# Issue order of the id-broadcast matmuls on the tensor engine, relative to the one-hot table selection

A Trainium2 kernel in raw Bass, reviewed for correctness before it was run.

## The reference

~~~python
import numpy as np
import jax
import jax.numpy as jnp
def _softmax(x, axis=-1):
    return jax.nn.softmax(x, axis=axis)
def _gelu(x):
    return jax.nn.gelu(x, approximate=True)
def _silu(x):
    return jax.nn.silu(x)
def _sigmoid(x):
    return jax.nn.sigmoid(x)
def _layernorm(x, axis=-1, eps=1e-05):
    m = jnp.mean(x, axis=axis, keepdims=True)
    v = jnp.var(x, axis=axis, keepdims=True)
    return (x - m) / jnp.sqrt(v + eps)
def _scatter_add(tgt, idx, src, axis=0):
    return tgt.at[idx].add(src)
def _segment_sum(src, seg, n):
    return jax.ops.segment_sum(src, seg, n)
kernel_name = 'mk_dlrm_tower_d1_rec_r8_11a2b3'
def setup_inputs(seed: int=0):
    np.random.seed(seed)
    _w = jnp.asarray
    def _rec_inputs():
        import jax
        import jax.numpy as jnp
        _tk = jax.random.key(seed)
        ids = jnp.stack([jax.random.randint(jax.random.fold_in(_tk, 200 + f), (512,), 0, v, jnp.int32) for f, v in enumerate([1000, 1250, 1000, 12500, 1000, 1000, 1250, 1000, 12500, 125000, 1000, 1000, 12500, 1000, 1250, 1000, 1250, 1000, 1000, 12500, 12500, 1250, 1000, 1000, 1250, 1000])], axis=1)
        tbl_0 = 0.05 * jax.random.normal(jax.random.fold_in(_tk, 500 + 0), (1000, 128), jnp.float32)
        tbl_1 = 0.05 * jax.random.normal(jax.random.fold_in(_tk, 500 + 1), (1250, 128), jnp.float32)
        tbl_2 = 0.05 * jax.random.normal(jax.random.fold_in(_tk, 500 + 2), (1000, 128), jnp.float32)
        tbl_3 = 0.05 * jax.random.normal(jax.random.fold_in(_tk, 500 + 3), (12500, 128), jnp.float32)
        tbl_4 = 0.05 * jax.random.normal(jax.random.fold_in(_tk, 500 + 4), (1000, 128), jnp.float32)
        tbl_5 = 0.05 * jax.random.normal(jax.random.fold_in(_tk, 500 + 5), (1000, 128), jnp.float32)
        tbl_6 = 0.05 * jax.random.normal(jax.random.fold_in(_tk, 500 + 6), (1250, 128), jnp.float32)
        tbl_7 = 0.05 * jax.random.normal(jax.random.fold_in(_tk, 500 + 7), (1000, 128), jnp.float32)
        tbl_8 = 0.05 * jax.random.normal(jax.random.fold_in(_tk, 500 + 8), (12500, 128), jnp.float32)
        tbl_9 = 0.05 * jax.random.normal(jax.random.fold_in(_tk, 500 + 9), (125000, 128), jnp.float32)
        tbl_10 = 0.05 * jax.random.normal(jax.random.fold_in(_tk, 500 + 10), (1000, 128), jnp.float32)
        tbl_11 = 0.05 * jax.random.normal(jax.random.fold_in(_tk, 500 + 11), (1000, 128), jnp.float32)
        tbl_12 = 0.05 * jax.random.normal(jax.random.fold_in(_tk, 500 + 12), (12500, 128), jnp.float32)
        tbl_13 = 0.05 * jax.random.normal(jax.random.fold_in(_tk, 500 + 13), (1000, 128), jnp.float32)
        tbl_14 = 0.05 * jax.random.normal(jax.random.fold_in(_tk, 500 + 14), (1250, 128), jnp.float32)
        tbl_15 = 0.05 * jax.random.normal(jax.random.fold_in(_tk, 500 + 15), (1000, 128), jnp.float32)
        tbl_16 = 0.05 * jax.random.normal(jax.random.fold_in(_tk, 500 + 16), (1250, 128), jnp.float32)
        tbl_17 = 0.05 * jax.random.normal(jax.random.fold_in(_tk, 500 + 17), (1000, 128), jnp.float32)
        tbl_18 = 0.05 * jax.random.normal(jax.random.fold_in(_tk, 500 + 18), (1000, 128), jnp.float32)
        tbl_19 = 0.05 * jax.random.normal(jax.random.fold_in(_tk, 500 + 19), (12500, 128), jnp.float32)
        tbl_20 = 0.05 * jax.random.normal(jax.random.fold_in(_tk, 500 + 20), (12500, 128), jnp.float32)
        tbl_21 = 0.05 * jax.random.normal(jax.random.fold_in(_tk, 500 + 21), (1250, 128), jnp.float32)
        tbl_22 = 0.05 * jax.random.normal(jax.random.fold_in(_tk, 500 + 22), (1000, 128), jnp.float32)
        tbl_23 = 0.05 * jax.random.normal(jax.random.fold_in(_tk, 500 + 23), (1000, 128), jnp.float32)
        tbl_24 = 0.05 * jax.random.normal(jax.random.fold_in(_tk, 500 + 24), (1250, 128), jnp.float32)
        tbl_25 = 0.05 * jax.random.normal(jax.random.fold_in(_tk, 500 + 25), (1000, 128), jnp.float32)
        _rk = jax.random.fold_in(_tk, 7)
        r_dense = -0.000520686 + 1.00062 * jax.random.normal(jax.random.fold_in(_rk, 101), (512, 128), jnp.float32)
        W_top1 = 0.0456912 * jax.random.normal(jax.random.fold_in(_tk, 801), (479, 512), jnp.float32)
        W_top2 = 0.0441942 * jax.random.normal(jax.random.fold_in(_tk, 802), (512, 256), jnp.float32)
        W_top3 = 0.0625 * jax.random.normal(jax.random.fold_in(_tk, 803), (256, 1), jnp.float32)
        b_top1 = jnp.zeros((512,), jnp.float32)
        b_top2 = jnp.zeros((256,), jnp.float32)
        return (r_dense, ids, tbl_0, tbl_1, tbl_2, tbl_3, tbl_4, tbl_5, tbl_6, tbl_7, tbl_8, tbl_9, tbl_10, tbl_11, tbl_12, tbl_13, tbl_14, tbl_15, tbl_16, tbl_17, tbl_18, tbl_19, tbl_20, tbl_21, tbl_22, tbl_23, tbl_24, tbl_25, W_top1, b_top1, W_top2, b_top2, W_top3)
    r_dense, ids, tbl_0, tbl_1, tbl_2, tbl_3, tbl_4, tbl_5, tbl_6, tbl_7, tbl_8, tbl_9, tbl_10, tbl_11, tbl_12, tbl_13, tbl_14, tbl_15, tbl_16, tbl_17, tbl_18, tbl_19, tbl_20, tbl_21, tbl_22, tbl_23, tbl_24, tbl_25, W_top1, b_top1, W_top2, b_top2, W_top3 = _rec_inputs()
    def _L0_rec_setup():
        import jax, jax.numpy as jnp
        import numpy as np
        B, NUM_EMBS, D = (2048, 26, 128)
        key = jax.random.key(seed)
        k1, k2 = jax.random.split(key)
        dense = jax.random.normal(k1, (B, D), dtype=jnp.float32)
        embs = jax.random.normal(k2, (B, NUM_EMBS, D), dtype=jnp.float32)
        return {'dense': dense, 'embs': embs}
    _L0_rec_all = _L0_rec_setup()
    _L0_rec_in = {k: v for k, v in _L0_rec_all.items() if k in ()}
    del _L0_rec_all
    return {'r_dense': r_dense, 'ids': ids, 'tbl_0': tbl_0, 'tbl_1': tbl_1, 'tbl_2': tbl_2, 'tbl_3': tbl_3, 'tbl_4': tbl_4, 'tbl_5': tbl_5, 'tbl_6': tbl_6, 'tbl_7': tbl_7, 'tbl_8': tbl_8, 'tbl_9': tbl_9, 'tbl_10': tbl_10, 'tbl_11': tbl_11, 'tbl_12': tbl_12, 'tbl_13': tbl_13, 'tbl_14': tbl_14, 'tbl_15': tbl_15, 'tbl_16': tbl_16, 'tbl_17': tbl_17, 'tbl_18': tbl_18, 'tbl_19': tbl_19, 'tbl_20': tbl_20, 'tbl_21': tbl_21, 'tbl_22': tbl_22, 'tbl_23': tbl_23, 'tbl_24': tbl_24, 'tbl_25': tbl_25, 'W_top1': W_top1, 'b_top1': b_top1, 'W_top2': W_top2, 'b_top2': b_top2, 'W_top3': W_top3}
def reference(r_dense, ids, tbl_0, tbl_1, tbl_2, tbl_3, tbl_4, tbl_5, tbl_6, tbl_7, tbl_8, tbl_9, tbl_10, tbl_11, tbl_12, tbl_13, tbl_14, tbl_15, tbl_16, tbl_17, tbl_18, tbl_19, tbl_20, tbl_21, tbl_22, tbl_23, tbl_24, tbl_25, W_top1, b_top1, W_top2, b_top2, W_top3):
    import jax
    import jax.numpy as jnp
    def _L0_rec_ref(dense, embs):
        import jax, jax.numpy as jnp
        import numpy as np
        B, NUM_EMBS, D = (2048, 26, 128)
        T = jnp.concatenate([dense[:, None, :], embs], axis=1)
        N = T.shape[1]
        Z = jnp.einsum('bnd,bmd->bnm', T, T)
        iu0, iu1 = jnp.triu_indices(N, k=1)
        return Z[:, iu0, iu1]
    e = jnp.stack([tbl_0[ids[:, 0]], tbl_1[ids[:, 1]], tbl_2[ids[:, 2]], tbl_3[ids[:, 3]], tbl_4[ids[:, 4]], tbl_5[ids[:, 5]], tbl_6[ids[:, 6]], tbl_7[ids[:, 7]], tbl_8[ids[:, 8]], tbl_9[ids[:, 9]], tbl_10[ids[:, 10]], tbl_11[ids[:, 11]], tbl_12[ids[:, 12]], tbl_13[ids[:, 13]], tbl_14[ids[:, 14]], tbl_15[ids[:, 15]], tbl_16[ids[:, 16]], tbl_17[ids[:, 17]], tbl_18[ids[:, 18]], tbl_19[ids[:, 19]], tbl_20[ids[:, 20]], tbl_21[ids[:, 21]], tbl_22[ids[:, 22]], tbl_23[ids[:, 23]], tbl_24[ids[:, 24]], tbl_25[ids[:, 25]]], axis=1)
    z = _L0_rec_ref(r_dense, e)
    z = z.reshape(z.shape[0], -1)
    h = jnp.concatenate([z, r_dense], axis=1)
    h = jnp.maximum(h @ W_top1 + b_top1, 0.0)
    h = jnp.maximum(h @ W_top2 + b_top2, 0.0)
    y = h @ W_top3
    return y
_drawn_inputs = setup_inputs
def setup_inputs(seed=0):
    import zlib
    import numpy as np
    out = dict(_drawn_inputs(seed))
    spreads = {'b_top1': (0.0, 0.1), 'b_top2': (0.0, 0.1)}
    factors = {}
    for name, (base, spread) in spreads.items():
        noise = np.random.default_rng([zlib.crc32(name.encode()), seed]).standard_normal(out[name].shape)
        drawn = base * np.exp(spread * noise) if base else spread * noise
        out[name] = jnp.asarray(drawn.astype(out[name].dtype))
    for name, factor in factors.items():
        out[name] = (out[name] * factor).astype(out[name].dtype)
    return out
~~~

## The kernel before

This version passed the check below.

~~~python
from contextlib import ExitStack
import concourse.bass as bass
from concourse import mybir
F32 = mybir.dt.float32
F32R = mybir.dt.float32r
I32 = mybir.dt.int32
ALU = mybir.AluOpType
ACT = mybir.ActivationFunctionType
P = 128
QUAD = 32
SLOTS = 28
ROWS_PER_PART = 8
CHOSEN_FROM = {1: 8, 2: 4, 3: 2}
PACK = [
    (0, 14, [(14, 1, 0), (14, 0, 1)]),
    (0, 7, [(2, 14, 14), (7, 1, 0), (7, 0, 1)]),
    (0, 4, [(4, 7, 7), (4, 1, 0), (3, 0, 1)]),
    (0, 2, [(4, 7, 7), (2, 1, 0), (2, 0, 1)]),
    (0, 1, [(4, 7, 7), (2, 2, 2)]),
    (4, 5, [(4, 7, 7), (2, 0, 1)]),
    (5, 6, [(4, 7, 7)]),
]
def pack_order():
    order = []
    for n0, m0, dims in PACK:
        at = [(n0, m0)]
        for count, dn, dm in dims:
            at = [(n + i * dn, m + i * dm) for n, m in at for i in range(count)]
        order += at
    assert sorted(order) == [(n, m) for n in range(SLOTS) for m in range(n + 1, SLOTS)]
    return order
def slot_plan(table_rows):
    fit = [f for f, r in enumerate(table_rows) if r % ROWS_PER_PART == 0 and r // ROWS_PER_PART <= P]
    chosen, start = [], []
    for t, count in sorted(CHOSEN_FROM.items()):
        chosen += fit[len(chosen):len(chosen) + count]
        start += [t] * count
    assert len(chosen) == sum(CHOSEN_FROM.values())
    rest = [f for f in range(len(table_rows)) if f not in chosen]
    slots = [0] + [f + 1 for f in rest + chosen[::-1]]
    return slots, chosen, start
def w1_rows(table_rows, depth):
    slots, _, _ = slot_plan(table_rows)
    nf = len(slots)
    rows = []
    for n, m in pack_order():
        if max(n, m) < nf:
            a, b = sorted((slots[n], slots[m]))
            rows.append(a * (nf - 1) - a * (a - 1) // 2 + b - a - 1)
        else:
            rows.append(0)
    rows += [0] * (-len(rows) % P)
    return rows + [nf * (nf - 1) // 2 + d for d in range(depth)]
def tower_program(nc, r_dense, ids, tables, w1_laid, b_top1, W_top2, b_top2, W_top3, out):
    B, D = r_dense.shape
    NT = len(tables)
    TILES = B // P
    _, K1, H1 = w1_laid.shape
    H2 = W_top2.shape[1]
    M1, M2 = H1 // P, H2 // P
    NP = SLOTS * (SLOTS - 1) // 2
    PK = -(-NP // P)
    slots, chosen, start = slot_plan([t.shape[0] for t in tables])
    NF = len(slots)
    NCH = len(chosen)
    CR = tables[chosen[0]].shape[0] // ROWS_PER_PART
    CHUNKS = ROWS_PER_PART
    LEN = P * SLOTS
    HALF = QUAD // 2
    assert D == P and NF < SLOTS and K1 == PK + 1
    def gathered(t):
        return NF - sum(1 for s in start if s <= t)
    def groups(t):
        return [list(range(a, min(a + 4, gathered(t)))) for a in range(0, gathered(t), 4)]
    STEPS = []
    STEPS.append(("ids",))
    ch = 0
    for q in range(len(groups(0))):
        STEPS.append(("turn", 0, q))
        STEPS.append(("choose", ch))
        ch += 1
    last = TILES - 1
    for t in range(TILES):
        STEPS.append(("products", t))
        after = [("turn", t + 1, q) for q in range(len(groups(t + 1)))] if t < last else []
        todo = len([s for s in start if s <= t + 1]) - ch if t < last else 0
        extra = [("choose", ch + i) for i in range(todo)]
        ch += todo
        if after:
            STEPS.append(after.pop(0))
        STEPS.append(("pack", t))
        if extra:
            STEPS.append(extra.pop(0))
        STEPS.append(("layer1", t))
        if after:
            STEPS.append(after.pop(0))
        STEPS.append(("layer2", t))
        if after:
            STEPS.append(after.pop(0))
        STEPS.append(("layer3", t))
        while after or extra:
            if extra:
                STEPS.append(extra.pop(0))
            if after:
                STEPS.append(after.pop(0))
    items = [s for s in STEPS if s[0] in ("turn", "choose")]
    item_no = {s: i for i, s in enumerate(items)}
    emptied_by, emptied_count = [], []
    n_by = {"dve": 0, "act": 0}
    for i, s in enumerate(items):
        who = "act" if s[0] == "choose" or s[1] > 0 or s[2] % 2 else "dve"
        n_by[who] += 1
        emptied_by.append(who)
        emptied_count.append(n_by[who])
    def items_of(t):
        return [i for i, s in enumerate(items)
                if (s[0] == "turn" and s[1] == t) or (s[0] == "choose" and start[s[1]] <= t)]
    def width(j):
        return (TILES - start[j]) * P
    with ExitStack() as ctx:
        def sb(name, shape, dt=F32):
            return ctx.enter_context(nc.sbuf_tensor("sb_" + name, shape, dt))
        def psum(name, shape):
            return ctx.enter_context(nc.psum_tensor("ps_" + name, shape, F32))
        def sem(name):
            return ctx.enter_context(nc.semaphore(name))
        TABLES_AHEAD = 3
        SPLITS = 2
        ONE_HOTS = 4
        ids_sb = sb("ids", [P, TILES, NT], I32)
        ids_f = sb("ids_f", [P, TILES, NT])
        ids_t = sb("ids_t", [NT, B], F32R)
        pick = sb("pick", [NT, NCH, P], F32R)
        part_no = sb("part_no", [1, P], I32)
        minus_8p = sb("minus_8p", [1, P], F32R)
        ones = sb("ones", [1, B], F32R)
        dense_sb = sb("dense", [P, TILES, D])
        rows = sb("rows", [P, sum(gathered(t) - 1 for t in range(TILES)), D])
        ident = sb("ident", [P, P])
        table = sb("table", [CR, TABLES_AHEAD, CHUNKS, D])
        table_hi = sb("table_hi", [CR, SPLITS, CHUNKS, D], F32R)
        table_lo = sb("table_lo", [CR, SPLITS, CHUNKS, D], F32R)
        one_hot = sb("one_hot", [CR, ONE_HOTS, B], F32R)
        feats = sb("feats", [P, TILES, LEN + 8])
        spread = sb("spread", [P, NF, QUAD])
        packed = sb("packed", [P, PK * P])
        pairs = sb("pairs", [P, 2, PK, P])
        dense_t = sb("dense_t", [P, B])
        w1 = sb("w1", [P, K1, H1])
        w2 = sb("w2", [P, M1, H2])
        w3 = sb("w3", [P, M2])
        b1 = sb("b1", [P, M1])
        b2 = sb("b2", [P, M2])
        h1 = sb("h1", [P, M1, P])
        h2 = sb("h2", [P, M2, P])
        y_sb = sb("y", [1, B])
        turned_ps = psum("turned", [P, 2, 4 * P])
        ids_ps = psum("ids", [P, 2, 4 * P])
        prod_ps = psum("prod", [P, 2 * HALF, QUAD])
        pack_ps = psum("pack", [P, 4, P])
        mlp_ps = psum("mlp", [P, 4, P])
        ids_in = sem("ids_in")
        dense_in = sem("dense_in")
        rows_in = {(t, q): sem(f"rows_in_{t}_{q}") for t in range(TILES) for q in range(len(groups(t)))}
        table_in = [sem(f"table_in_{r}") for r in range(TABLES_AHEAD)]
        weights_in = sem("weights_in")
        bias_in = sem("bias_in")
        ident_zero = sem("ident_zero")
        ident_ready = sem("ident_ready")
        part_no_ready = sem("part_no_ready")
        picks_ready = sem("picks_ready")
        blanks_ready = sem("blanks_ready")
        ids_f_ready = sem("ids_f_ready")
        ids_turned = sem("ids_turned")
        ids_t_ready = sem("ids_t_ready")
        ids_spread = sem("ids_spread")
        hi_ready = sem("hi_ready")
        lo_ready = sem("lo_ready")
        one_hot_ready = sem("one_hot_ready")
        one_hot_used = sem("one_hot_used")
        turned = sem("turned")
        emptied = {"dve": sem("emptied_by_dve"), "act": sem("emptied_by_act")}
        prods_ready = sem("prods_ready")
        spread_ready = sem("spread_ready")
        packed_ready = sem("packed_ready")
        packs_turned = sem("packs_turned")
        pairs_ready = sem("pairs_ready")
        h1_summed = sem("h1_summed")
        h1_ready = sem("h1_ready")
        h2_summed = sem("h2_summed")
        h2_ready = sem("h2_ready")
        y_summed = sem("y_summed")
        y_ready = sem("y_ready")
        out_done = sem("out_done")
        block = ctx.enter_context(nc.Block())
        row_at = {}
        for t in range(TILES):
            for s in range(1, gathered(t)):
                row_at[t, s] = len(row_at)
        def feats_of(t):
            return feats[:, t, 0:LEN].rearrange("p (b s) -> p s b", s=SLOTS)
        def empty(who, copy, wait, step):
            i = item_no[step]
            if emptied_by[i] != who:
                return
            bank = turned_ps[:, i % 2, :]
            if step[0] == "turn":
                _, t, q = step
                wait(turned, len([s for s in items[:i + 1] if s[0] == "turn"]))
                g = groups(t)[q]
                if q == 0:
                    copy(dense_t[:, t * P:(t + 1) * P], bank[:, 0:P])
                done = copy(feats_of(t)[:, g[0]:g[-1] + 1, :],
                            bank[:, 0:len(g) * P].rearrange("p (s b) -> p s b", b=P))
            else:
                j = step[1]
                slot = NF - 1 - j
                wait(one_hot_used, CHUNKS * (j + 1))
                dst = feats[:, start[j]:TILES, 0:LEN].rearrange("p t (b s) -> p t b s", s=SLOTS)[:, :, :, slot]
                done = copy(dst, bank[:, 0:width(j)].rearrange("p (t b) -> p t b", b=P))
            done.then_inc(emptied[who], 1)
        def load_table(q, j):
            src = tables[chosen[j]].rearrange("(p c) d -> p c d", c=ROWS_PER_PART)
            cut = CR // 16 * 16
            for a, b in ((0, cut), (cut, CR)):
                q.dma_start(table[a:b, j % TABLES_AHEAD, :, :], src[a:b]).then_inc(table_in[j % TABLES_AHEAD], 16)
        @block.sync
        def _(sp):
            sp.dma_start(ids_sb[:, :, :], ids.rearrange("(t p) f -> p t f", p=P)).then_inc(ids_in, 16)
            load_table(sp, 0)
            sp.dma_start(dense_sb[:, :, :], r_dense.rearrange("(t p) d -> p t d", p=P)).then_inc(dense_in, 16)
            for j in range(1, TABLES_AHEAD):
                load_table(sp, j)
            sp.dma_start(w1[:, :, :], w1_laid).then_inc(weights_in, 16)
            sp.dma_start(w2[:, :, :], W_top2.rearrange("(c p) n -> p c n", p=P)).then_inc(weights_in, 16)
            sp.dma_start(w3[:, :], W_top3.rearrange("(c p) n -> p (c n)", p=P),
                         allow_slow_non_contiguous=True).then_inc(weights_in, 16)
            sp.dma_start(b1[:, :], b_top1.rearrange("(c p) -> p c", p=P),
                         allow_slow_non_contiguous=True).then_inc(bias_in, 16)
            sp.dma_start(b2[:, :], b_top2.rearrange("(c p) -> p c", p=P),
                         allow_slow_non_contiguous=True).then_inc(bias_in, 16)
            for j in range(TABLES_AHEAD, NCH):
                sp.wait_ge(lo_ready, j - TABLES_AHEAD + 1)
                load_table(sp, j)
            sp.wait_ge(y_ready, TILES)
            sp.dma_start(out.rearrange("b n -> n b"), y_sb[:, :]).then_inc(out_done, 16)
            sp.wait_ge(out_done, 16)
        @block.gpsimd
        def _(pool):
            pool.memset(ident[:, :], 0.0).then_inc(ident_zero, 1)
            pool.iota(part_no[:, :], [[1, P]], base=0, channel_multiplier=0).then_inc(part_no_ready, 1)
            pool.wait_ge(ident_zero, 1)
            pool.affine_select(out=ident[:, :], in_=ident[:, :], compare_op=ALU.not_equal, fill=1.0,
                               base=0, pattern=[[-1, P]], channel_multiplier=1).then_inc(ident_ready, 1)
            pool.wait_ge(ids_in, 16)
            for t in range(TILES):
                for q, group in enumerate(groups(t)):
                    for s in group:
                        if s > 0:
                            f = slots[s] - 1
                            pool.indirect_dma_start(
                                rows[:, row_at[t, s], :], None, tables[f],
                                bass.IndirectOffsetOnAxis(ids_sb[:, t, f:f + 1], 0)).then_inc(rows_in[t, q], 16)
        @block.vector
        def _(dve):
            dve.memset(ones[:, :].bitcast(F32), 1.0).then_inc(blanks_ready, 1)
            dve.memset(feats[:, :, 0:LEN].rearrange("p t (b s) -> p t b s", s=SLOTS)[:, :, :, NF:SLOTS],
                       0.0).then_inc(blanks_ready, 1)
            dve.memset(feats[:, :, LEN:LEN + 8], 0.0).then_inc(blanks_ready, 1)
            dve.memset(packed[:, NP:PK * P], 0.0).then_inc(blanks_ready, 1)
            for step in STEPS:
                if step[0] == "ids":
                    dve.wait_ge(ids_in, 16)
                    dve.tensor_copy(ids_f[:, :, :], ids_sb[:, :, :]).then_inc(ids_f_ready, 1)
                    dve.wait_ge(ids_turned, 1)
                    dve.tensor_copy(ids_t[:, :], ids_ps[0:NT, 0, :]).then_inc(ids_t_ready, 1)
                if step[0] == "choose":
                    j = step[1]
                    dve.wait_ge(hi_ready, j + 1)
                    if j >= SPLITS:
                        dve.wait_ge(one_hot_used, CHUNKS * (j - SPLITS + 1))
                    dve.tensor_tensor(table_lo[:, j % SPLITS, :, :], table[:, j % TABLES_AHEAD, :, :],
                                      table_hi[:, j % SPLITS, :, :], ALU.subtract).then_inc(lo_ready, 1)
                    dve.wait_ge(ids_spread, j + 1)
                    for c in range(CHUNKS):
                        n = j * CHUNKS + c
                        if n >= ONE_HOTS:
                            dve.wait_ge(one_hot_used, n - ONE_HOTS + 1)
                        dve.tensor_scalar(one_hot[:, n % ONE_HOTS, 0:width(j)], ids_ps[0:CR, j % 2, 0:width(j)],
                                          float(c), None, ALU.is_equal).then_inc(one_hot_ready, 1)
                if step[0] in ("turn", "choose"):
                    empty("dve", dve.tensor_copy, dve.wait_ge, step)
                if step[0] == "products":
                    t = step[1]
                    dve.wait_ge(prods_ready, t + 1)
                    if t >= 1:
                        dve.wait_ge(packed_ready, t)
                    dve.transpose(spread[:, :, :], prod_ps[:, :, 0:NF].rearrange("p i n -> p n i")).then_inc(spread_ready, 1)
                if step[0] == "pack":
                    t = step[1]
                    dve.wait_ge(packs_turned, t + 1)
                    if t >= 2:
                        dve.wait_ge(h1_summed, t - 1)
                    dve.tensor_copy(pairs[:, t % 2, :, :], pack_ps[:, 0:PK, :]).then_inc(pairs_ready, 1)
                if step[0] == "layer3":
                    t = step[1]
                    dve.wait_ge(y_summed, t + 1)
                    dve.tensor_copy(y_sb[:, t * P:(t + 1) * P], mlp_ps[0:1, M2, :]).then_inc(y_ready, 1)
        @block.scalar
        def _(act):
            act.wait_ge(part_no_ready, 1)
            act.mul(minus_8p[:, :], part_no[:, :], -float(ROWS_PER_PART)).then_inc(picks_ready, 1)
            act.wait_ge(ident_ready, 1)
            for j in range(NCH):
                act.copy(pick[:, j, :], ident[0:NT, chosen[j]:chosen[j] + 1].to_broadcast([NT, P])).then_inc(picks_ready, 1)
            for step in STEPS:
                if step[0] == "choose":
                    j = step[1]
                    act.wait_ge(table_in[j % TABLES_AHEAD], 32 * (j // TABLES_AHEAD + 1))
                    if j >= SPLITS:
                        act.wait_ge(one_hot_used, CHUNKS * (j - SPLITS + 1))
                    act.copy(table_hi[:, j % SPLITS, :, :], table[:, j % TABLES_AHEAD, :, :]).then_inc(hi_ready, 1)
                if step[0] in ("turn", "choose"):
                    empty("act", act.copy, act.wait_ge, step)
                if step[0] == "products":
                    t = step[1]
                    act.wait_ge(spread_ready, t + 1)
                    if t >= 1:
                        act.wait_ge(packs_turned, t)
                    at = 0
                    for n0, m0, dims in PACK:
                        src = spread[:, n0, m0:m0 + 1]
                        pattern = [list(src.ap[0])] + [[dn * QUAD + dm, count] for count, dn, dm in dims]
                        src = bass.AP(src.tensor, src.offset, pattern)
                        count = 1
                        for c, _, _ in dims:
                            count *= c
                        dst = packed[:, at:at + count]
                        dst = bass.AP(dst.tensor, dst.offset, [list(dst.ap[0])] + [
                            [count_after(dims, i), dims[i][0]] for i in range(len(dims))])
                        done = act.copy(dst, src)
                        at += count
                    done.then_inc(packed_ready, 1)
                if step[0] == "layer1":
                    t = step[1]
                    if t == 0:
                        act.wait_ge(bias_in, 32)
                    act.wait_ge(h1_summed, t + 1)
                    for c in range(M1):
                        done = act.activation(h1[:, c, :], mlp_ps[:, c, :], ACT.Relu, bias=b1[:, c:c + 1])
                    done.then_inc(h1_ready, 1)
                if step[0] == "layer2":
                    t = step[1]
                    act.wait_ge(h2_summed, t + 1)
                    for c in range(M2):
                        done = act.activation(h2[:, c, :], mlp_ps[:, c, :], ACT.Relu, bias=b2[:, c:c + 1])
                    done.then_inc(h2_ready, 1)
        @block.tensor
        def _(pe):
            def bank_free(i):
                if i >= 2:
                    pe.wait_ge(emptied[emptied_by[i - 2]], emptied_count[i - 2])
            for step in STEPS:
                if step[0] == "ids":
                    pe.wait_ge(ident_ready, 1)
                    pe.wait_ge(ids_f_ready, 1)
                    for t in range(TILES):
                        done = pe.transpose(ids_ps[0:NT, 0, t * P:(t + 1) * P], ids_f[:, t, :], ident[:, :])
                    done.then_inc(ids_turned, 1)
                    pe.wait_ge(ids_t_ready, 1)
                    pe.wait_ge(picks_ready, 1 + NCH)
                    pe.wait_ge(blanks_ready, 4)
                if step[0] == "turn":
                    _, t, q = step
                    i = item_no[step]
                    group = groups(t)[q]
                    if (t, q) == (0, 0):
                        pe.wait_ge(dense_in, 16)
                    bank_free(i)
                    pe.wait_ge(rows_in[t, q], 16 * len([s for s in group if s > 0]))
                    for k, s in enumerate(group):
                        src = dense_sb[:, t, :] if s == 0 else rows[:, row_at[t, s], :]
                        done = pe.transpose(turned_ps[:, i % 2, k * P:(k + 1) * P], src, ident[:, :])
                    done.then_inc(turned, 1)
                if step[0] == "choose":
                    j = step[1]
                    i = item_no[step]
                    w = width(j)
                    if j >= 2:
                        pe.wait_ge(one_hot_ready, CHUNKS * (j - 1))
                    pe.matmul(ids_ps[:, j % 2, 0:w], pick[:, j, :], ids_t[:, B - w:B], start=True, stop=False)
                    pe.matmul(ids_ps[:, j % 2, 0:w], minus_8p[:, :], ones[:, 0:w],
                              start=False, stop=True).then_inc(ids_spread, 1)
                    bank_free(i)
                    pe.wait_ge(lo_ready, j + 1)
                    for c in range(CHUNKS):
                        n = j * CHUNKS + c
                        pe.wait_ge(one_hot_ready, n + 1)
                        hot = one_hot[:, n % ONE_HOTS, 0:w]
                        pe.matmul(turned_ps[:, i % 2, 0:w], table_hi[:, j % SPLITS, c, :], hot, start=(c == 0), stop=False)
                        done = pe.matmul(turned_ps[:, i % 2, 0:w], table_lo[:, j % SPLITS, c, :], hot,
                                         start=False, stop=(c == CHUNKS - 1))
                        done.then_inc(one_hot_used, 1)
                if step[0] == "products":
                    t = step[1]
                    for who in ("dve", "act"):
                        counts = [emptied_count[i] for i in items_of(t) if emptied_by[i] == who]
                        if counts:
                            pe.wait_ge(emptied[who], max(counts))
                    if t >= 1:
                        pe.wait_ge(spread_ready, t)
                    for i in range(QUAD):
                        for quad in range(P // QUAD):
                            at = (quad * QUAD + i) * SLOTS
                            done = pe.matmul(prod_ps[quad * QUAD:(quad + 1) * QUAD, i, 0:NF],
                                             feats[:, t, at:at + QUAD], feats[:, t, at:at + NF],
                                             start=True, stop=True)
                    done.then_inc(prods_ready, 1)
                if step[0] == "pack":
                    t = step[1]
                    pe.wait_ge(packed_ready, t + 1)
                    if t >= 1:
                        pe.wait_ge(pairs_ready, t)
                    for k in range(PK):
                        done = pe.transpose(pack_ps[:, k, :], packed[:, k * P:(k + 1) * P], ident[:, :])
                    done.then_inc(packs_turned, 1)
                if step[0] == "layer1":
                    t = step[1]
                    pe.wait_ge(pairs_ready, t + 1)
                    if t == 0:
                        pe.wait_ge(weights_in, 48)
                    else:
                        pe.wait_ge(y_ready, t)
                    for c in range(M1):
                        for k in range(K1):
                            part = pairs[:, t % 2, k, :] if k < PK else dense_t[:, t * P:(t + 1) * P]
                            done = pe.matmul(mlp_ps[:, c, :], w1[:, k, c * P:(c + 1) * P], part,
                                             start=(k == 0), stop=(k == K1 - 1))
                    done.then_inc(h1_summed, 1)
                if step[0] == "layer2":
                    t = step[1]
                    pe.wait_ge(h1_ready, t + 1)
                    for c in range(M2):
                        for k in range(M1):
                            done = pe.matmul(mlp_ps[:, c, :], w2[:, k, c * P:(c + 1) * P], h1[:, k, :],
                                             start=(k == 0), stop=(k == M1 - 1))
                    done.then_inc(h2_summed, 1)
                if step[0] == "layer3":
                    t = step[1]
                    pe.wait_ge(h2_ready, t + 1)
                    for k in range(M2):
                        done = pe.matmul(mlp_ps[0:1, M2, :], w3[:, k:k + 1], h2[:, k, :],
                                         start=(k == 0), stop=(k == M2 - 1))
                    done.then_inc(y_summed, 1)
def count_after(dims, i):
    count = 1
    for c, _, _ in dims[i + 1:]:
        count *= c
    return count
def kernel(**inputs):
    import numpy as np
    import concourse.bacc as bacc
    from concourse.bass_utils import run_bass_kernel_spmd
    nc = bacc.Bacc("TRN2", target_bir_lowering=False, num_devices=1)
    batch, depth = inputs["r_dense"].shape
    tables = [f"tbl_{i}" for i in range(inputs["ids"].shape[1])]
    order = w1_rows([inputs[name].shape[0] for name in tables], depth)
    laid = np.asarray(inputs["W_top1"])[np.array(order)]
    laid = laid.reshape(len(order) // P, P, -1).transpose(1, 0, 2)
    arrays, aps = {}, {}
    for name, value in {**inputs, "W_top1": laid}.items():
        a = np.ascontiguousarray(value)
        arrays[f"in_{name}"] = a
        aps[name] = nc.dram_tensor(f"in_{name}", a.shape, mybir.dt.from_np(a.dtype), kind="ExternalInput").ap()
    out = nc.dram_tensor("out_y", (batch, 1), F32, kind="ExternalOutput").ap()
    tower_program(nc, aps["r_dense"], aps["ids"], [aps[name] for name in tables], aps["W_top1"],
                  aps["b_top1"], aps["W_top2"], aps["b_top2"], aps["W_top3"], out)
    r = run_bass_kernel_spmd(nc, [arrays], core_ids=[0])
    return r.results[0]["out_y"]
~~~

## The change

For each table looked up by one-hot matmul, the tensor engine first broadcasts the row ids, less 8p, into one of two PSUM banks, and the vector engine compares that bank with c to build the one-hots. The change moves this pair of matmuls into a helper, `spread_ids(j)`, and issues it two tables ahead. The first two broadcasts follow the id transpose, and each later one is issued after the selection matmuls of the table that last used the same bank. The vector engine should then find its ids already in place.

~~~diff
--- before.py
+++ after.py
@@ -359,8 +359,13 @@
         def _(pe):
             def bank_free(i):
                 if i >= 2:
                     pe.wait_ge(emptied[emptied_by[i - 2]], emptied_count[i - 2])
+            def spread_ids(j):
+                w = width(j)
+                pe.matmul(ids_ps[:, j % 2, 0:w], pick[:, j, :], ids_t[:, B - w:B], start=True, stop=False)
+                pe.matmul(ids_ps[:, j % 2, 0:w], minus_8p[:, :], ones[:, 0:w],
+                          start=False, stop=True).then_inc(ids_spread, 1)
             for step in STEPS:
                 if step[0] == "ids":
                     pe.wait_ge(ident_ready, 1)
                     pe.wait_ge(ids_f_ready, 1)
@@ -369,8 +374,10 @@
                     done.then_inc(ids_turned, 1)
                     pe.wait_ge(ids_t_ready, 1)
                     pe.wait_ge(picks_ready, 1 + NCH)
                     pe.wait_ge(blanks_ready, 4)
+                    spread_ids(0)
+                    spread_ids(1)
                 if step[0] == "turn":
                     _, t, q = step
                     i = item_no[step]
                     group = groups(t)[q]
@@ -385,13 +392,8 @@
                 if step[0] == "choose":
                     j = step[1]
                     i = item_no[step]
                     w = width(j)
-                    if j >= 2:
-                        pe.wait_ge(one_hot_ready, CHUNKS * (j - 1))
-                    pe.matmul(ids_ps[:, j % 2, 0:w], pick[:, j, :], ids_t[:, B - w:B], start=True, stop=False)
-                    pe.matmul(ids_ps[:, j % 2, 0:w], minus_8p[:, :], ones[:, 0:w],
-                              start=False, stop=True).then_inc(ids_spread, 1)
                     bank_free(i)
                     pe.wait_ge(lo_ready, j + 1)
                     for c in range(CHUNKS):
                         n = j * CHUNKS + c
@@ -400,8 +402,10 @@
                         pe.matmul(turned_ps[:, i % 2, 0:w], table_hi[:, j % SPLITS, c, :], hot, start=(c == 0), stop=False)
                         done = pe.matmul(turned_ps[:, i % 2, 0:w], table_lo[:, j % SPLITS, c, :], hot,
                                          start=False, stop=(c == CHUNKS - 1))
                         done.then_inc(one_hot_used, 1)
+                    if j + 2 < NCH:
+                        spread_ids(j + 2)
                 if step[0] == "products":
                     t = step[1]
                     for who in ("dve", "act"):
                         counts = [emptied_count[i] for i in items_of(t) if emptied_by[i] == who]
~~~

## The check

The check is the build for the chip, then a run in the instruction-level simulator with its race detector on. The run must end, and the outputs must be finite and agree with the reference within bounds. The ways it can end:

A. it passes
B. a data race: two accesses to the same memory (SBUF, PSUM or DRAM) that nothing orders, a PSUM bank conflict among them
C. a semaphore race: a wait that different increments can meet, or an increment or clear that is not ordered with a wait and can change what the wait sees
D. deadlock or hang: instructions wait on each other for ever, whether the build finds the cycle, the simulator stops, or the run times out
E. NaN or inf turns up in an output or on the way
F. wrong values: finite, but they differ from the reference by more than the check allows
G. a read of memory that was never written or still holds another tile's data, or an access out of bounds
H. the build refuses the kernel: no space, an operand or instruction that the hardware rules do not allow, or a check of the builder such as low-precision accumulation
I. the chip stops the program with an error

## The review, before the run

**`ids_ps` bank reuse (largest risk).** `spread_ids(j + 2)` writes bank `(j + 2) % 2`, the bank that the eight one-hot `tensor_scalar` ops of table j read. The deleted line was `pe.wait_ge(one_hot_ready, CHUNKS * (j - 1))`. In the new place the loop just above has executed `pe.wait_ge(one_hot_ready, n + 1)` up to n = 8j+7, so PE has seen `one_hot_ready` ≥ 8(j+1). For j = 0 that is 8, so all of table 0's compares are done before table 2's ids overwrite bank 0. The old wait for table 2 was also 8. The guard is still there, only implicit.

**Bank conflict.** While DVE reads bank j%2 for table j, the only other id matmul PE can be running is `spread_ids(j+1)`, in the other bank. `ids_ps` is [128, 2, 512] fp32, exactly one 2 KiB bank per index.

**Start-up.** The id transposes write bank 0 and DVE copies them to `ids_t`. `pe.wait_ge(ids_t_ready, 1)` stands before `spread_ids(0)`, so bank 0 is free. Bank 1 has had no earlier user. Both calls also follow `picks_ready` ≥ 1 + NCH = 15 (one `minus_8p`, fourteen `pick`) and `blanks_ready` ≥ 4 (`ones` included), so every operand is written.

**Counts.** NCH is 14. The `ids_spread` increments are 2 at start plus j = 0..11, which gives 14. `choose` steps appear in order 0..13 (seven beside tile 0's turns, then 1, 4 and 2). Only PE increments the semaphore, in program order, so DVE's `ids_spread` ≥ j+1 means exactly that spread j has finished. DVE may see a value one ahead, which is harmless with `wait_ge`.

**Widths.** w is 384 for j < 8, 256 for 8–11 and 128 for 12–13. The helper computes `width(j)` from its own argument, so `spread_ids(8)`, issued after table 6, uses 256. The reader uses `0:width(8)`. The slice `ids_t[:, B - w:B]` is unchanged.

**Accumulation.** Each pair is start then stop with nothing between. The call follows the c loop, so the `turned_ps` group is closed, and that group is in another bank anyway.

**Ordering lost from the later spread.** DVE's `ids_spread` wait now proves less: only that PE has finished table j-2, not that it has reached table j. What DVE writes afterwards has its own guards:
- `one_hot` slot n%4 waits `one_hot_used` ≥ n-3, and that increment is on the second of the two matmuls that read the slot.
- `table_lo` waits `one_hot_used` ≥ 8(j-1), before the id wait.
- `spread`, `pairs` and `y_sb` wait on `packed_ready`, `h1_summed` and `y_summed`.
- The `turned_ps` evacuation waits on `turned`.

**ACT and SP.** Neither waits on `ids_spread`. `table_hi` reuse rests on `one_hot_used`, which is downstream of `lo_ready` and hence of DVE's read of the old `table_hi`. Reuse of `table` rests on `lo_ready`.

**`turned_ps`.** `bank_free(i)` still precedes the first selection matmul, with unchanged `emptied` values.

**Deadlock.** PE has the same waits in the same order, less one already implied. The moved matmuls need nothing that is not ready after the ids step and the j loop. DVE can now get at most four one-hots into the next table before `one_hot_used` stops it. Those need `hi_ready` for that table, `one_hot_used` counts from earlier tables, and an id spread issued two tables ahead or in the ids step. No edge points forward in step order.

**Build and numerics.** Operands, dtypes and shapes match the previous version. The only change is issue order, so the sums are the same. `w` is still defined in `choose` for the selection matmuls.

The place that deserves the least trust is `spread_ids(j + 2)`, which has no wait of its own and relies on the last `one_hot_ready` wait of the loop above. The count closes it.

Chances: A 95%, B 2%, C 1%, D 1%, E 0%, F 0.5%, G 0%, H 0.5%, I 0%.

Forecast: A

## The result

The version passed the check.

## Which parts matter

Each of these was run through the same check:

- the change without its part at lines 373 to 373 (from `if step[0] == "turn":`) of the kernel before: deadlocked ("DeadlockException: Deadlock detected! / simulate(): machine quiescent with 53 timeline(s) still parked — deadlock: /   core 0 I-2017: parked on SemWait { wait: SyncWait { sync_type: semaphore, id: 96, ant_name: Some("barrier_Pool_Activation_PE_DVE_SP_gather"), wait_mode: sem_ge_imm, wait_value: Some(4), wait_reg: None }, receive_overhead_ns: 8 }")
- the change without its part at lines 389 to 393 (from `if j >= 2:`) of the kernel before: failed with a data race ("PsumBankConflict: PSUM bank conflict (core 0): DVE READ(ps_ids) and the earlier PE WRITE(ps_ids) both use PSUM bank 2, partitions 0-31, and nothing orders them: the earlier instruction is PE instruction #14 and engine DVE is only synchronized with PE instructions through #12. Two engines may not access one 2048-byte PSUM bank within the same 32-partition quadrant at the same time, reads included and whether or not their bytes overlap (here partitions 0-127 on PE and 0-124 on DVE): the bank is one single-ported RAM per partition and the hardware does not ")

## Why

The change keeps the ordering that protects a reused `ids_ps` bank, which is now carried by a wait that belongs to other work. DVE's `ids_spread` wait proves less than before about how far PE has come, and what DVE writes after it has guards of its own.

**Reuse of an `ids_ps` bank.** `spread_ids(j + 2)` writes the bank that table j's eight `tensor_scalar` compares read. The old guard was `pe.wait_ge(one_hot_ready, CHUNKS * (j - 1))` in table j's own step, which for table j+2 asks for 8(j+1). The new call has no wait of its own, but it follows the chunk loop. The loop's last `pe.wait_ge(one_hot_ready, n + 1)` has n = 8j + 7, which is the same 8(j+1). Only DVE increments this semaphore, once per compare, so that value means table j's compares are finished. Placed above the loop, the call would have been covered only up to 8j, when table j's compares may not yet have read the bank. That variant was not run.

**Removal of the old pair.** This part was run without, and the run decides it. With the old matmuls left in `choose`, the tool reported "DVE READ(ps_ids) and the earlier PE WRITE(ps_ids) both use PSUM bank 2". `turned_ps` takes two banks and `ids_ps` comes next, so bank 2 is `ids_ps` index 0.

Counting only PE matmuls and transposes from 1 gives the following:
- four id transposes, #1 to #4;
- two early spreads, #5 to #8;
- four transposes of the first turn, #9 to #12;
- the duplicated pair of table 0, #13 and #14.

On that numbering, which is an inference, DVE's wait on `turned` covers #12, and its `ids_spread` wait was already met by the early spread. For table 0 no `one_hot_ready` wait stands before the old pair on PE either, so the repeated write of bank 0 is unordered with DVE's compares. The early issue and the removal therefore belong together.

**The two calls at the start.** This part was also run without, and it deadlocked. In code order, DVE's `choose` step for table 0 has `dve.wait_ge(ids_spread, j + 1)`, a wait for 1, ahead of its first compare. PE's step for table 0 has `pe.wait_ge(one_hot_ready, n + 1)`, also a wait for 1, ahead of the first remaining spread, `spread_ids(2)`. DVE waits for a spread that PE issues only after the loop, and PE waits for a compare that DVE cannot start. The tool text names only a barrier wait and 53 parked timelines; the cycle is read from the code.

**Counts.** NCH is 14. Two spreads at the start and twelve for j = 0 to 11 make 14 increments of `ids_spread`, issued in table order, so DVE's wait for j+1 is met by spread j. Without `if j + 2 < NCH:`, j = 12 would ask for `width(14)`, past the end of `start`. That was not run.

**Start-up operands.** Bank 0 first holds the transposed ids. `pe.wait_ge(ids_t_ready, 1)` comes before `spread_ids(0)`, so DVE has copied them out. The waits on `picks_ready` and `blanks_ready` also come before both calls.

**Not settled.** No run isolates the implicit `one_hot_ready` guard, the start-up waits or the widths. Nothing shown says whether the earlier issue saves time.

## On a chip

The bank reuse rests on `one_hot_ready` being attached to the compares themselves, and the Trainium skill's PSUM page says that increments attached to an engine instruction fire on completion. The same page says that the chip does not stall on a bank collision but raises an error and can return wrong data, so this ordering matters there too. Nothing shown gives a chip run, its float32r rounding, or the time gained.

## The review in hindsight

The review forecast A and was right. The deciding step was to set the deleted wait against the last wait of the loop above the new call: "PE has seen `one_hot_ready` ≥ 8(j+1)". Both come to 8 for table 2, so the guard had moved rather than vanished.

Its count of `ids_spread`, two at the start plus twelve, agrees with the passing run, in which DVE's last wait on it asks for 14. The run without the two starting calls shows that those calls are needed; it does not test the count.

One small inaccuracy does not affect the result. The review says that DVE's `ids_spread` wait now proves "only that PE has finished table j-2". That holds from table 2 on. For tables 0 and 1 it proves only that PE has finished that table's spread in the ids step. For those tables the `table_lo` slots are new, and each `one_hot` slot is new or guarded by the four-slot `one_hot_used` wait.

The review did not mention that the early spreads depend on the removal of the old pair. The two runs together show that the starting calls and the removal depend on each other, but the version under review contained both.

## What to carry to other kernels

When a producer is issued earlier and its explicit wait disappears, find the wait that already stands before the new place and compare the two values with numbers, for the same buffer slot. When work is issued ahead by some distance, check that the first items are issued before the loop and that the old issue is removed. In the runs here, leaving out the first gave a deadlock, and leaving out the second gave a PSUM bank conflict.
